# Attention rework: score layout with the two key sources as outer dimension, one bias for both, value matmuls over four query blocks at a time, with retuned pools and schedule

A Trainium2 kernel in Tile, reviewed for correctness before it was run.

## The reference

~~~python
import numpy as np
import jax
import jax.numpy as jnp
def _softmax(x, axis=-1):
    return jax.nn.softmax(x, axis=axis)
def _gelu(x):
    return jax.nn.gelu(x, approximate=True)
def _silu(x):
    return jax.nn.silu(x)
def _sigmoid(x):
    return jax.nn.sigmoid(x)
def _layernorm(x, axis=-1, eps=1e-05):
    m = jnp.mean(x, axis=axis, keepdims=True)
    v = jnp.var(x, axis=axis, keepdims=True)
    return (x - m) / jnp.sqrt(v + eps)
def _scatter_add(tgt, idx, src, axis=0):
    return tgt.at[idx].add(src)
def _segment_sum(src, seg, n):
    return jax.ops.segment_sum(src, seg, n)
kernel_name = 'mk_flamingo_gated_d1_seqx_r4_439fe1'
def setup_inputs(seed: int=0):
    np.random.seed(seed)
    _w = jnp.asarray
    def _rec_inputs():
        import jax
        import jax.numpy as jnp
        _rk = jax.random.key(seed)
        x = -0.0002928 + 1 * jax.random.normal(jax.random.fold_in(_rk, 1), (8, 256, 512), jnp.float32)
        _lenS = 256 - jax.random.randint(jax.random.fold_in(_rk, 7), (8,), 0, max(1, 256 // 4) + 1, jnp.int32)
        _lenS2 = 256 - jax.random.randint(jax.random.fold_in(_rk, 8), (8,), 0, max(1, 256 // 4) + 1, jnp.int32)
        _ctx_2048P = jax.random.normal(jax.random.fold_in(_rk, 11), (8, 16, 512), jnp.float32)
        _ctx_2048c = jax.random.dirichlet(jax.random.fold_in(_rk, 511), 0.3 * jnp.ones((16,), jnp.float32), (8, 256))
        _ctx_2048t = jnp.einsum('bsk,bkd->bsd', _ctx_2048c, _ctx_2048P)
        _ctx_2048t = _ctx_2048t * jax.lax.rsqrt(jnp.mean(jnp.square(_ctx_2048t)) + 1e-12) * 0.953939
        ctx_2048 = -1.39393e-06 + 0.999914 * (_ctx_2048t + 0.3 * jax.random.normal(jax.random.fold_in(_rk, 611), (8, 256, 512), jnp.float32))
        _g = jax.random.normal(jax.random.fold_in(_rk, 9001), (2, 1), jnp.float32)
        _g = jnp.sign(_g) * jnp.maximum(jnp.abs(_g), 1.0) + (_g == 0) * 1.0
        g_xattn = _g[0]
        g_ffn = _g[1]
        return (x, ctx_2048, g_xattn, g_ffn)
    x, ctx_2048, g_xattn, g_ffn = _rec_inputs()
    def _L0_xattn_setup():
        import jax, jax.numpy as jnp
        import numpy as np
        HID = 512
        H = 32
        HK = 8
        G = H // HK
        D = HID // H
        T = 256
        W_ATT = 64
        W_SSM = 64
        def _heads(x, n):
            B, Tt, _ = x.shape
            return x.reshape(B, Tt, n, D).transpose(0, 2, 1, 3)
        def _attend(q, k, v):
            pos = jnp.arange(T)
            rel = pos[None, :] - pos[:, None]
            slopes = jnp.power(2.0, -8.0 * jnp.arange(H, dtype=jnp.float32) / H)
            alibi = slopes[:, None, None] * rel.astype(jnp.float32)
            bias = jnp.concatenate([alibi, alibi], axis=-1)
            delta = -rel
            ssm_mask = (delta >= 0) & (delta < W_SSM)
            att_mask = (delta >= 0) & (delta < W_ATT)
            mask = jnp.concatenate([ssm_mask, att_mask], axis=-1)
            scores = jnp.einsum('bhqd,bhkd->bhqk', q, k) / np.sqrt(D).astype(np.float32)
            scores = scores + bias[None]
            scores = jnp.where(mask[None, None], scores, -jnp.inf)
            wei = jax.nn.softmax(scores, axis=-1)
            return jnp.einsum('bhqk,bhkd->bhqd', wei, v)
        key = jax.random.key(seed)
        ks = jax.random.split(key, 8)
        s = lambda fan_in: 1.0 / np.sqrt(fan_in)
        return {'hidden_states': jax.random.normal(ks[0], (2, T, HID), jnp.float32), 'ssm_states': jax.random.normal(ks[1], (2, T, HID), jnp.float32), 'Wq': jax.random.normal(ks[2], (2 * HID, HID), jnp.float32) * s(2 * HID), 'Wk': jax.random.normal(ks[3], (HID, HK * D), jnp.float32) * s(HID), 'Wv': jax.random.normal(ks[4], (HID, HK * D), jnp.float32) * s(HID), 'Wsk': jax.random.normal(ks[5], (HID, HK * D), jnp.float32) * s(HID), 'Wsv': jax.random.normal(ks[6], (HID, HK * D), jnp.float32) * s(HID), 'Wo': jax.random.normal(ks[7], (HID, HID), jnp.float32) * s(HID)}
    _L0_xattn_all = _L0_xattn_setup()
    _L0_xattn_in = {k: v for k, v in _L0_xattn_all.items() if k in ('Wq', 'Wk', 'Wv', 'Wsk', 'Wsv', 'Wo')}
    del _L0_xattn_all
    def _L0_ffn_setup():
        import jax, jax.numpy as jnp
        import numpy as np
        H = 512
        I = 256
        K = 8
        E = 128
        TOPK = 4
        EPS = 1e-08
        key = jax.random.key(seed)
        ks = jax.random.split(key, 10)
        s = 0.02
        return {'x': jax.random.normal(ks[0], (4, 512, H), jnp.float32), 'w_router': jax.random.normal(ks[1], (H, E), jnp.float32) * s, 'w_gate': jax.random.normal(ks[2], (H, K * I), jnp.float32) * s, 'w_up': jax.random.normal(ks[3], (H, K * I), jnp.float32) * s, 'w_down': jax.random.normal(ks[4], (I, H), jnp.float32) * s, 'amplitudes': jax.random.normal(ks[5], (E, K, 2), jnp.float32) * 0.1, 'expert_scale': jnp.ones((E,), jnp.float32), 'shared_w_gate': jax.random.normal(ks[6], (H, 2 * I), jnp.float32) * s, 'shared_w_up': jax.random.normal(ks[7], (H, 2 * I), jnp.float32) * s, 'shared_w_down': jax.random.normal(ks[8], (2 * I, H), jnp.float32) * s}
    _L0_ffn_all = _L0_ffn_setup()
    _L0_ffn_in = {k: v for k, v in _L0_ffn_all.items() if k in ('w_router', 'w_gate', 'w_up', 'w_down', 'amplitudes', 'expert_scale', 'shared_w_gate', 'shared_w_up', 'shared_w_down')}
    del _L0_ffn_all
    return {'x': x, 'ctx_2048': ctx_2048, 'g_xattn': g_xattn, 'g_ffn': g_ffn, 'L0_xattn_Wq': _L0_xattn_in['Wq'], 'L0_xattn_Wk': _L0_xattn_in['Wk'], 'L0_xattn_Wv': _L0_xattn_in['Wv'], 'L0_xattn_Wsk': _L0_xattn_in['Wsk'], 'L0_xattn_Wsv': _L0_xattn_in['Wsv'], 'L0_xattn_Wo': _L0_xattn_in['Wo'], 'L0_ffn_w_router': _L0_ffn_in['w_router'], 'L0_ffn_w_gate': _L0_ffn_in['w_gate'], 'L0_ffn_w_up': _L0_ffn_in['w_up'], 'L0_ffn_w_down': _L0_ffn_in['w_down'], 'L0_ffn_amplitudes': _L0_ffn_in['amplitudes'], 'L0_ffn_expert_scale': _L0_ffn_in['expert_scale'], 'L0_ffn_shared_w_gate': _L0_ffn_in['shared_w_gate'], 'L0_ffn_shared_w_up': _L0_ffn_in['shared_w_up'], 'L0_ffn_shared_w_down': _L0_ffn_in['shared_w_down']}
def reference(x, ctx_2048, g_xattn, g_ffn, L0_xattn_Wq, L0_xattn_Wk, L0_xattn_Wv, L0_xattn_Wsk, L0_xattn_Wsv, L0_xattn_Wo, L0_ffn_w_router, L0_ffn_w_gate, L0_ffn_w_up, L0_ffn_w_down, L0_ffn_amplitudes, L0_ffn_expert_scale, L0_ffn_shared_w_gate, L0_ffn_shared_w_up, L0_ffn_shared_w_down):
    import jax
    import jax.numpy as jnp
    def _L0_xattn_ref(hidden_states, ssm_states, Wq, Wk, Wv, Wsk, Wsv, Wo):
        import jax, jax.numpy as jnp
        import numpy as np
        HID = 512
        H = 32
        HK = 8
        G = H // HK
        D = HID // H
        T = 256
        W_ATT = 64
        W_SSM = 64
        def _heads(x, n):
            B, Tt, _ = x.shape
            return x.reshape(B, Tt, n, D).transpose(0, 2, 1, 3)
        def _attend(q, k, v):
            pos = jnp.arange(T)
            rel = pos[None, :] - pos[:, None]
            slopes = jnp.power(2.0, -8.0 * jnp.arange(H, dtype=jnp.float32) / H)
            alibi = slopes[:, None, None] * rel.astype(jnp.float32)
            bias = jnp.concatenate([alibi, alibi], axis=-1)
            delta = -rel
            ssm_mask = (delta >= 0) & (delta < W_SSM)
            att_mask = (delta >= 0) & (delta < W_ATT)
            mask = jnp.concatenate([ssm_mask, att_mask], axis=-1)
            scores = jnp.einsum('bhqd,bhkd->bhqk', q, k) / np.sqrt(D).astype(np.float32)
            scores = scores + bias[None]
            scores = jnp.where(mask[None, None], scores, -jnp.inf)
            wei = jax.nn.softmax(scores, axis=-1)
            return jnp.einsum('bhqk,bhkd->bhqd', wei, v)
        B = hidden_states.shape[0]
        q = _heads(jnp.concatenate([ssm_states, hidden_states], axis=-1) @ Wq, H)
        k = _heads(hidden_states @ Wk, HK)
        v = _heads(hidden_states @ Wv, HK)
        ssm_k = _heads(ssm_states @ Wsk, HK)
        ssm_v = _heads(ssm_states @ Wsv, HK)
        rep = lambda x: jnp.repeat(x, G, axis=1)
        kcat = jnp.concatenate([rep(ssm_k), rep(k)], axis=2)
        vcat = jnp.concatenate([rep(ssm_v), rep(v)], axis=2)
        o = _attend(q, kcat, vcat)
        o = o.transpose(0, 2, 1, 3).reshape(B, T, HID)
        return o @ Wo
    def _L0_ffn_ref(x, w_router, w_gate, w_up, w_down, amplitudes, expert_scale, shared_w_gate, shared_w_up, shared_w_down):
        import jax, jax.numpy as jnp
        import numpy as np
        H = 512
        I = 256
        K = 8
        E = 128
        TOPK = 4
        EPS = 1e-08
        B, S, _ = x.shape
        T = B * S
        xt = x.reshape(T, H)
        probs = jax.nn.softmax(xt @ w_router, axis=-1)
        topk_p, topk_idx = jax.lax.top_k(probs, TOPK)
        topk_w = topk_p / (jnp.sum(topk_p, axis=-1, keepdims=True) + EPS)
        gate = (xt @ w_gate).reshape(T, K, I)
        up = (xt @ w_up).reshape(T, K, I)
        basis = jax.nn.silu(gate) * up
        p = amplitudes[..., 0] ** 2 + amplitudes[..., 1] ** 2
        mix = p / (jnp.sum(p, axis=-1, keepdims=True) + EPS)
        mix_sel = mix[topk_idx]
        mixed = jnp.einsum('tek,tki->tei', mix_sel, basis)
        down = jnp.einsum('tei,ih->teh', mixed, w_down)
        coeff = topk_w * expert_scale[topk_idx]
        out = jnp.einsum('teh,te->th', down, coeff)
        shared = jax.nn.silu(xt @ shared_w_gate) * (xt @ shared_w_up) @ shared_w_down
        out = out + shared
        return out.reshape(B, S, H)
    x = x + jnp.tanh(g_xattn[0]) * _L0_xattn_ref(_layernorm(x, axis=-1), ctx_2048, L0_xattn_Wq, L0_xattn_Wk, L0_xattn_Wv, L0_xattn_Wsk, L0_xattn_Wsv, L0_xattn_Wo)
    x = x + jnp.tanh(g_ffn[0]) * _L0_ffn_ref(_layernorm(x, axis=-1), L0_ffn_w_router, L0_ffn_w_gate, L0_ffn_w_up, L0_ffn_w_down, L0_ffn_amplitudes, L0_ffn_expert_scale, L0_ffn_shared_w_gate, L0_ffn_shared_w_up, L0_ffn_shared_w_down)
    return x
_drawn_inputs = setup_inputs
def setup_inputs(seed=0):
    import zlib
    import numpy as np
    out = dict(_drawn_inputs(seed))
    spreads = {'L0_ffn_expert_scale': (1.0, 0.6)}
    factors = {'L0_ffn_w_router': 8.0,
     'L0_ffn_w_gate': 4.714,
     'L0_ffn_w_up': 4.611,
     'L0_ffn_w_down': 4.605,
     'L0_ffn_amplitudes': 8.0,
     'L0_ffn_shared_w_gate': 2.822,
     'L0_ffn_shared_w_up': 2.763,
     'L0_ffn_shared_w_down': 2.768}
    for name, (base, spread) in spreads.items():
        noise = np.random.default_rng([zlib.crc32(name.encode()), seed]).standard_normal(out[name].shape)
        drawn = base * np.exp(spread * noise) if base else spread * noise
        out[name] = jnp.asarray(drawn.astype(out[name].dtype))
    for name, factor in factors.items():
        out[name] = (out[name] * factor).astype(out[name].dtype)
    return out
~~~

## The kernel before

This version passed the check below.

~~~python
from contextlib import ExitStack
from itertools import chain
import concourse.bass as bass
import concourse.tile as tile
from concourse import mybir
from concourse._compat import with_exitstack
from concourse.masks import make_identity
F32 = mybir.dt.float32
I32 = mybir.dt.int32
AF = mybir.ActivationFunctionType
ALU = mybir.AluOpType
AX = mybir.AxisListType
P = 128
B, T, HID = 8, 256, 512
NT = T // P
NC = HID // P
H, HK, D = 32, 8, 16
G = H // HK
NPAIR = HK // 2
Q = 32
NB = T // Q
NW = 3
WIN = 64
COLS = NW * 2 * Q
NK, I = 8, 256
NK2 = NK // 2
E, TOPK = 128, 4
SI = 512
NSI = SI // P
LN_EPS, EPS = 1e-5, 1e-8
MASKED = 1e32
@with_exitstack
def gated_block(
    ctx: ExitStack,
    tc: tile.TileContext,
    x: bass.AP,
    context_t: bass.AP,
    g_xattn: bass.AP,
    g_ffn: bass.AP,
    wq: bass.AP,
    wk: bass.AP,
    wv: bass.AP,
    wsk: bass.AP,
    wsv: bass.AP,
    wo: bass.AP,
    w_router: bass.AP,
    w_gate: bass.AP,
    w_up: bass.AP,
    w_down: bass.AP,
    amplitudes: bass.AP,
    expert_scale: bass.AP,
    sw_gate: bass.AP,
    sw_up: bass.AP,
    sw_down: bass.AP,
    out: bass.AP,
):
    nc = tc.nc
    const = ctx.enter_context(tc.tile_pool(name="const", bufs=1))
    one = ctx.enter_context(tc.tile_pool(name="one", bufs=1))
    two = ctx.enter_context(tc.tile_pool(name="two", bufs=2))
    three = ctx.enter_context(tc.tile_pool(name="three", bufs=3))
    small = ctx.enter_context(tc.tile_pool(name="small", bufs=4))
    PS = bass.MemoryType.PSUM
    ps_sc = ctx.enter_context(tc.tile_pool(name="ps_sc", bufs=4, space=PS))
    ps_pj = ctx.enter_context(tc.tile_pool(name="ps_pj", bufs=1, space=PS))
    ps_tl = ctx.enter_context(tc.tile_pool(name="ps_tl", bufs=1, space=PS))
    ps_gu = ctx.enter_context(tc.tile_pool(name="ps_gu", bufs=2, space=PS))
    loaded = {}
    def load(b):
        xt = three.tile([P, NT, HID], F32, tag="x", name=f"x_{b}")
        ctT = two.tile([P, NC, T], F32, tag="ctT", name=f"ctT_{b}")
        nc.sync.dma_start(xt, x[b].rearrange("(t p) d -> p t d", p=P))
        nc.sync.dma_start(ctT, context_t[b].rearrange("(c p) t -> p c t", p=P))
        loaded[b] = xt, ctT
    def weight(src, rows, cols, name, eng):
        t = const.tile([P, rows // P, cols], F32, tag=name, name=name)
        eng.dma_start(t, src.rearrange("(c p) n -> p c n", p=P))
        return t
    load(0)
    wsk_sb = weight(wsk, HID, HK * D, "wsk", nc.scalar)
    wk_sb = weight(wk, HID, HK * D, "wk", nc.scalar)
    wq_sb = const.tile([P, 2 * NC, HID], F32, tag="wq", name="wq")
    for half, eng in enumerate((nc.scalar, nc.sync)):
        eng.dma_start(
            wq_sb[:, half * NC : (half + 1) * NC, :],
            wq[half * HID : (half + 1) * HID].rearrange("(c p) n -> p c n", p=P),
        )
    wsv_sb = weight(wsv, HID, HK * D, "wsv", nc.scalar)
    wv_sb = weight(wv, HID, HK * D, "wv", nc.sync)
    load(1)
    ident = const.tile([P, P], F32, tag="ident", name="ident")
    make_identity(nc, ident)
    neghalf = const.tile([P, NT], F32, tag="neghalf", name="neghalf")
    nc.gpsimd.memset(neghalf, -0.5)
    def norm(xt, tiles, name):
        n = len(tiles)
        stats = small.tile([P, NT, 6], F32, tag="stats", name=f"st_{name}")
        mv = small.tile([P, NT, 2], F32, tag="mv", name=f"mv_{name}")
        for j, t in enumerate(tiles):
            nc.vector.bn_stats(stats[:, j, :], xt[:, t, :])
            nc.vector.bn_aggr(mv[:, j, :], stats[:, j, :])
        veps = small.tile([P, NT], F32, tag="veps", name=f"ve_{name}")
        nc.vector.tensor_scalar(veps[:, :n], mv[:, :n, 1], LN_EPS, None, op0=ALU.add)
        rstd = small.tile([P, NT], F32, tag="rstd", name=f"rs_{name}")
        nc.gpsimd.tensor_tensor(rstd[:, :n], veps[:, :n], neghalf[:, :n], ALU.pow)
        def normed():
            xns = []
            for j, t in enumerate(tiles):
                xn = two.tile([P, HID], F32, tag="xn", name=f"xn_{name}_{t}")
                nc.vector.tensor_scalar(
                    xn, xt[:, t, :], mv[:, j, 0:1], rstd[:, j : j + 1],
                    op0=ALU.subtract, op1=ALU.mult,
                )
                xns.append(xn)
            return xns
        return normed
    def transposed(dst, src, t, name, bank):
        pt = bank([P, NC, P], f"tr_{name}_{t}")
        for c in range(NC):
            nc.tensor.transpose(pt[:, c, :], src[:, c * P : (c + 1) * P], ident)
        return lambda: nc.scalar.copy(dst[:, :, t * P : (t + 1) * P], pt)
    first_normed = norm(loaded[0][0], range(NT), "a0")()
    rows_i = const.tile([P, 1], I32, tag="rows_i", name="rows_i")
    nc.gpsimd.iota(rows_i, pattern=[[0, 1]], base=0, channel_multiplier=1)
    odd_i = const.tile([P, 1], I32, tag="odd_i", name="odd_i")
    nc.vector.tensor_scalar(
        odd_i, rows_i, D, D.bit_length() - 1, op0=ALU.bitwise_and, op1=ALU.logical_shift_right
    )
    kmask = const.tile([P, 2], F32, tag="kmask", name="kmask")
    nc.vector.tensor_copy(kmask[:, 1:2], odd_i)
    nc.vector.tensor_scalar(
        kmask[:, 0:1], kmask[:, 1:2], -1.0, 1.0, op0=ALU.mult, op1=ALU.add
    )
    dist = const.tile([P, NW * Q], F32, tag="dist", name="dist")
    slope = const.tile([P, 1], F32, tag="slope", name="slope")
    for g in range(G):
        d = dist[g * Q : (g + 1) * Q, :]
        nc.gpsimd.iota(
            d, pattern=[[-1, NW * Q]], base=WIN, channel_multiplier=1,
            allow_small_or_imprecise_dtypes=True,
        )
        nc.gpsimd.affine_select(
            out=d, in_=d, compare_op=ALU.is_ge, fill=MASKED, base=WIN,
            pattern=[[-1, NW * Q]], channel_multiplier=1,
        )
        nc.gpsimd.affine_select(
            out=d, in_=d, compare_op=ALU.is_ge, fill=MASKED, base=-1,
            pattern=[[1, NW * Q]], channel_multiplier=-1,
        )
        nc.gpsimd.memset(slope[g * Q : (g + 1) * Q, :], 2.0 ** (-8.0 * g / H))
    nbias = const.tile([P, HK, NW, 2, Q], F32, tag="nbias", name="nbias")
    for kv in range(HK):
        for s in range(2):
            nc.gpsimd.tensor_scalar(
                nbias[:, kv, :, s, :], dist.rearrange("p (w k) -> p w k", k=Q),
                slope, 2.0 ** (-8.0 * G * kv / H), op0=ALU.mult, op1=ALU.mult,
            )
    vpad = const.tile([P, NT * 2, (2 * HK + 1) * D], F32, tag="vpad", name="vpad")
    nc.gpsimd.memset(vpad.rearrange("p a n -> p (a n)"), 0.0)
    vbd = const.tile([P, P // Q, NT * 2, HK, 2 * D], F32, tag="vbd", name="vbd")
    gates = const.tile([P, 2], F32, tag="gates", name="gates")
    tg = const.tile([P, 2], F32, tag="tg", name="tg")
    wo_sb = const.tile([P, 2, 2, HID], F32, tag="wo", name="wo")
    mix = const.tile([E, NK], F32, tag="mix", name="mix")
    later = {}
    def other_weights():
        nc.sync.dma_start(gates[:, 0:1], g_xattn.partition_broadcast(P))
        nc.sync.dma_start(gates[:, 1:2], g_ffn.partition_broadcast(P))
        wo_v = wo.rearrange("(c kg r) n -> c r kg n", c=4, kg=4)
        for c in range(4):
            nc.sync.dma_start(
                wo_sb[c * 32 : (c + 1) * 32].rearrange("r kh gp n -> r (kh gp) n"), wo_v[c]
            )
        amp = const.tile([E, NK, 2], F32, tag="amp", name="amp")
        nc.sync.dma_start(amp, amplitudes)
        escale = const.tile([E, 1], F32, tag="escale", name="escale")
        nc.sync.dma_start(escale, expert_scale.rearrange("(e o) -> e o", o=1))
        later["wr"] = weight(w_router, HID, E, "wr", nc.sync)
        load_gu(0)
        load_gu(1)
        later["wd"] = weight(w_down, I, HID, "wd", nc.sync)
        later["sd"] = weight(sw_down, SI, HID, "sd", nc.sync)
        return amp, escale
    def coefficients(amp, escale):
        nc.scalar.activation(tg, gates, AF.Tanh)
        psq = const.tile([E, NK, 2], F32, tag="psq", name="psq")
        nc.gpsimd.tensor_tensor(psq, amp, amp, ALU.mult)
        nc.gpsimd.tensor_tensor(mix, psq[:, :, 0], psq[:, :, 1], ALU.add)
        msum = const.tile([E, 1], F32, tag="msum", name="msum")
        nc.vector.tensor_reduce(msum, mix, AX.X, ALU.add)
        nc.vector.tensor_scalar(msum, msum, EPS, None, op0=ALU.add)
        mrec = const.tile([E, 1], F32, tag="mrec", name="mrec")
        nc.vector.reciprocal(mrec, msum)
        nc.vector.tensor_scalar(mix, mix, mrec, escale, op0=ALU.mult, op1=ALU.mult)
        nc.vector.tensor_scalar(mix, mix, 0.5, None, op0=ALU.mult)
    wgu = {}
    PIECES = NK2 + 1
    def load_gu(i):
        if i >= B * PIECES:
            return
        k2 = i % PIECES
        for name, routed, shared in (("wg", w_gate, sw_gate), ("wu", w_up, sw_up)):
            t = two.tile([P, NC, 2 * I], F32, tag=name, name=f"{name}_{i}")
            src = routed[:, k2 * 2 * I : (k2 + 1) * 2 * I] if k2 < NK2 else shared
            nc.sync.dma_start(t, src.rearrange("(c p) n -> p c n", p=P))
            wgu[name, i] = t
    AFTER, BEFORE = 2.5, 2.0
    projected = {}
    def project(b):
        def bank(shape, name):
            pool, tag = (ps_gu, "gu") if b < 2 else (ps_pj, "pj")
            return pool.tile(shape, F32, tag=tag, name=name)
        if b > 1:
            load(b)
            yield 14.0
        xt, ctT = loaded[b]
        if b == 0:
            xns = first_normed
        else:
            normed = norm(xt, range(NT), f"a{b}")
            yield 3.0
            xns = normed()
            yield 3.0
        xnT = two.tile([P, NC, T], F32, tag="xo", name=f"xnT_{b}")
        for t in range(NT):
            evict = transposed(xnT, xns[t], t, f"x{b}", bank)
            yield AFTER
            evict()
            yield BEFORE
        kT = two.tile([P, 2, NB, 2, Q], F32, tag="kT", name=f"kT_{b}")
        pk = bank([P, 2, T], f"pk_{b}")
        for s, (w_sb, src) in enumerate(((wsk_sb, ctT), (wk_sb, xnT))):
            for c in range(NC):
                nc.tensor.matmul(
                    pk[:, s, :], lhsT=w_sb[:, c, :], rhs=src[:, c, :],
                    start=(c == 0), stop=(c == NC - 1),
                )
            yield AFTER
        for par in range(2):
            for s in range(2):
                nc.scalar.activation(
                    kT[:, par, :, s, :], pk[:, s, :].rearrange("p (b k) -> p b k", k=Q),
                    AF.Copy, scale=kmask[:, par : par + 1],
                )
        yield BEFORE
        qT = two.tile([P, NB, G, Q], F32, tag="qT", name=f"qT_{b}")
        for g in range(G):
            pq = bank([P, T], f"pq_{b}_{g}")
            for c in range(2 * NC):
                nc.tensor.matmul(
                    pq, lhsT=wq_sb[:, c, g * P : (g + 1) * P],
                    rhs=(ctT if c < NC else xnT)[:, c % NC, :],
                    start=(c == 0), stop=(c == 2 * NC - 1),
                )
                if c % NC == NC - 1:
                    yield AFTER
            nc.scalar.activation(
                qT[:, :, g, :], pq.rearrange("p (b q) -> p b q", q=Q), AF.Copy, scale=-0.25
            )
            yield BEFORE
        projected[b] = kT, qT
        pv = bank([P, NT, 2, HK * D], f"pv_{b}")
        for t in range(NT):
            for s, (w_sb, src) in enumerate(((wsv_sb, ctT), (wv_sb, xnT))):
                for c in range(NC):
                    nc.tensor.matmul(
                        pv[:, t, s, :], lhsT=src[:, c, t * P : (t + 1) * P], rhs=w_sb[:, c, :],
                        start=(c == 0), stop=(c == NC - 1),
                    )
            yield AFTER
        nc.scalar.copy(
            vpad[:, :, D:].rearrange("p a (k r) -> p a k r", r=2 * D)[:, :, :, :D],
            pv.rearrange("p t s (k d) -> p (t s) k d", d=D),
        )
        yield BEFORE
    def attention(b):
        kT, qT = projected.pop(b)
        oT = two.tile([P, 2, 2, T], F32, tag="xo", name=f"oT_{b}")
        groups = [
            (par, qb)
            for t in range(NT)
            for par in range(2)
            for qb in range(t * NB // NT, (t + 1) * NB // NT, 2)
        ]
        def first_col(qb):
            return max(0, NW - 1 - qb) * 2 * Q
        def score(i):
            par, qb0 = groups[i]
            scs = [
                ps_sc.tile([P, 2 * COLS + 2 * Q], F32, tag="sc", name=f"sc_{b}_{i}_{p}")
                for p in range(NPAIR)
            ]
            for j in range(2):
                qb = qb0 + j
                first = max(0, qb - NW + 1)
                for p in range(NPAIR):
                    rows = slice(32 * p, 32 * (p + 1))
                    nc.tensor.matmul(
                        scs[p][:, j * COLS + first_col(qb) : (j + 1) * COLS],
                        lhsT=qT[rows, qb].rearrange("p g q -> p (g q)"),
                        rhs=kT[rows, par, first : qb + 1].rearrange("p b s k -> p (b s k)"),
                        start=True, stop=True,
                    )
            return scs
        def soften(i, j, p, scs, pr, nmax, den):
            par, qb0 = groups[i]
            lo = first_col(qb0 + j)
            nc.vector.tensor_tensor_reduce(
                out=pr[:, p, lo:], in0=scs[p][:, j * COLS + lo : (j + 1) * COLS],
                in1=nbias[:, 2 * p + par].rearrange("p w s k -> p (w s k)")[:, lo:],
                scale=1.0, scalar=3.0e38, op0=ALU.add, op1=ALU.min,
                accum_out=nmax[:, p : p + 1],
            )
            nc.scalar.activation(
                pr[:, p, lo:], pr[:, p, lo:], AF.Exp,
                bias=nmax[:, p : p + 1], scale=-1.0, accum_out=den[:, p : p + 1],
            )
        def divide(i, j, pr, den):
            lo = first_col(groups[i][1] + j)
            rden = small.tile([P, NPAIR], F32, tag="rden", name=f"rd_{b}_{i}_{j}")
            nc.vector.reciprocal(rden, den)
            for p in range(NPAIR):
                nc.gpsimd.tensor_scalar(
                    pr[:, p, lo:], pr[:, p, lo:], rden[:, p : p + 1], 1.0,
                    op0=ALU.mult, op1=ALU.mult,
                )
        def turn(i, j, pr, pt):
            lo = first_col(groups[i][1] + j)
            nc.vector.transpose(pt[:, j, :, lo:], pr[:, :, lo:])
        def values(i, s, pt, scs):
            par, qb0 = groups[i]
            kbs = range(max(0, qb0 - NW + 1), qb0 + 2)
            for kb in kbs:
                lo, hi = max(kb, qb0) - qb0, min(kb + NW, qb0 + 2) - qb0
                for c in range(NPAIR):
                    for gp in range(2):
                        rows = slice(64 * gp, 64 * (gp + 1))
                        col = ((NW - 1 - qb0 - lo + kb) * 2 + s) * Q
                        at = pt[rows, lo, c, col : col + Q]
                        moving = bass.AP(
                            tensor=at.tensor, offset=at.offset,
                            ap=[list(at.ap[0]), [NPAIR * COLS - 2 * Q, hi - lo], [1, Q]],
                        )
                        nc.tensor.matmul(
                            scs[gp][
                                32 * c : 32 * (c + 1), 2 * COLS + lo * Q : 2 * COLS + hi * Q
                            ],
                            lhsT=vbd[
                                rows, kb % (P // Q), kb // (P // Q) * 2 + s, 2 * c + par, :
                            ],
                            rhs=moving,
                            start=(kb == kbs[0] and s == 0),
                            stop=(kb == kbs[-1] and s == 1),
                            skip_group_check=True,
                        )
        def take(i, scs):
            par, qb0 = groups[i]
            for gp in range(2):
                nc.scalar.copy(
                    oT[:, gp, par, qb0 * Q : (qb0 + 2) * Q], scs[gp][:, 2 * COLS :]
                )
        n = len(groups)
        prs, dens, pts = {}, {}, {}
        for u in range(2 * n + 4):
            i, j = divmod(u, 2)
            if u == 1:
                for qd in range(P // Q):
                    for g in range(G):
                        at = D * (1 - g % 2)
                        nc.sync.dma_start(
                            vbd[g * Q : (g + 1) * Q, qd].rearrange("p a k r -> p a (k r)"),
                            vpad[qd * Q : (qd + 1) * Q, :, at : at + 2 * HK * D],
                        )
            if j == 0:
                if i < n:
                    scs = score(i)
                else:
                    scs = [
                        ps_sc.tile([P, 2 * COLS + 2 * Q], F32, tag="sc", name=f"sc_{b}_{i}_{p}")
                        for p in range(2)
                    ]
            if i >= 2:
                values(i - 2, j, pts[i - 2], scs)
                if j == 1:
                    pts.pop(i - 2)
            if i < n:
                prs[u] = small.tile([P, NPAIR, COLS], F32, tag="pr", name=f"pr_{b}_{u}")
                nmax = small.tile([P, NPAIR], F32, tag="nmax", name=f"nm_{b}_{u}")
                dens[u] = small.tile([P, NPAIR], F32, tag="den", name=f"dn_{b}_{u}")
            yield 1.0
            for step, ps in enumerate(((0,), (1, 2), (3,))):
                for p in ps:
                    if i < n:
                        soften(i, j, p, scs, prs[u], nmax, dens[u])
                if step == 1 and j == 1 and i >= 2:
                    take(i - 2, scs)
                    if i - 2 == n // 2 - 1:
                        start(tail(b, 0, oT), 0.37, total=37.0)
                if step == 0 and 0 <= u - 1 < 2 * n:
                    divide((u - 1) // 2, (u - 1) % 2, prs[u - 1], dens.pop(u - 1))
                if step == 2 and 0 <= u - 2 < 2 * n:
                    if j == 0:
                        pts[i - 1] = two.tile(
                            [P, 2, NPAIR, COLS], F32, tag="pt", name=f"pt_{b}_{i - 1}"
                        )
                    turn(i - 1, j, prs.pop(u - 2), pts[i - 1])
                if u < 2 * n + 2:
                    yield 1.0 if i < n else 0.5
        start(tail(b, 1, oT), 0.37 if b > 0 else 0.30, total=37.0)
        yield 0.1
    hTs, coef = {}, {}
    def tail(b, t, oT):
        def bank(shape, name):
            return ps_tl.tile(shape, F32, tag="tl", name=name)
        n = f"{b}_{t}"
        xt, _ = loaded[b]
        yield 2.0
        po = bank([P, HID], f"po_{n}")
        for ch in range(4):
            nc.tensor.matmul(
                po, lhsT=oT[:, ch // 2, ch % 2, t * P : (t + 1) * P],
                rhs=wo_sb[:, ch % 2, ch // 2, :], start=(ch == 0), stop=(ch == 3),
            )
        yield 4.5
        nc.vector.scalar_tensor_tensor(
            out=xt[:, t, :], in0=po, scalar=tg[:, 0:1], in1=xt[:, t, :],
            op0=ALU.mult, op1=ALU.add,
        )
        normed = norm(xt, [t], f"f{b}")
        yield 2.5
        (xn,) = normed()
        yield 3.0
        if t == 0:
            hTs[b] = two.tile([P, NC, T], F32, tag="hT", name=f"hT_{b}")
        hT = hTs[b]
        evict = transposed(hT, xn, t, f"f{b}", bank)
        yield 3.0
        evict()
        yield 1.5
        pl = bank([P, E], f"pl_{n}")
        for c in range(NC):
            nc.tensor.matmul(
                pl, lhsT=hT[:, c, t * P : (t + 1) * P], rhs=later["wr"][:, c, :],
                start=(c == 0), stop=(c == NC - 1),
            )
        yield 3.5
        nmax = small.tile([P, 1], F32, tag="rnm", name=f"rnm_{n}")
        nc.vector.tensor_reduce(nmax, pl, AX.X, ALU.max, negate=True)
        prob = two.tile([P, E + 4], F32, tag="prob", name=f"prob_{n}")
        nc.gpsimd.memset(prob[:, E:], -1.0)
        den = small.tile([P, 1], F32, tag="rdn", name=f"rdn_{n}")
        nc.scalar.activation(prob[:, :E], pl, AF.Exp, bias=nmax, scale=1.0, accum_out=den)
        yield 2.5
        rden = small.tile([P, 1], F32, tag="rrd", name=f"rrd_{n}")
        nc.vector.reciprocal(rden, den)
        nc.vector.tensor_scalar(prob[:, :E], prob[:, :E], rden, None, op0=ALU.mult)
        top = small.tile([P, 8], F32, tag="top", name=f"top_{n}")
        nc.vector.max(out=top, in_=prob[:, :E])
        tsum = small.tile([P, 1], F32, tag="tsum", name=f"tsum_{n}")
        nc.vector.tensor_reduce(tsum, top[:, :TOPK], AX.X, ALU.add)
        nc.vector.memset(top[:, TOPK:], -1.0)
        rest = two.tile([P, E + 4], F32, tag="rest", name=f"rest_{n}")
        nc.vector.match_replace(out=rest, in_to_replace=top, in_values=prob, imm_value=0.0)
        sel = rest[:, :E]
        nc.vector.tensor_sub(sel, prob[:, :E], sel)
        nc.vector.tensor_scalar(tsum, tsum, EPS, None, op0=ALU.add)
        rts = small.tile([P, 1], F32, tag="rts", name=f"rts_{n}")
        nc.vector.reciprocal(rts, tsum)
        yield 4.0
        pst = bank([P, P], f"pst_{n}")
        nc.tensor.transpose(pst, sel, ident)
        yield 3.0
        selT = one.tile([P, P], F32, tag="selT", name=f"selT_{n}")
        nc.scalar.copy(selT, pst)
        yield 1.5
        pc = bank([P, NK], f"pc_{n}")
        nc.tensor.matmul(pc, lhsT=selT, rhs=mix, start=True, stop=True)
        yield 3.0
        cf = small.tile([P, NK], F32, tag="cf", name=f"cf_{n}")
        nc.vector.tensor_scalar(cf, pc, rts, None, op0=ALU.mult)
        coef[b, t] = cf
        yield 0.0
    def feed_forward(b):
        hT = hTs[b]
        xt, _ = loaded.pop(b)
        late = None
        mixed = [one.tile([P, I], F32, tag=f"mixed{t}", name=f"mixed_{b}_{t}") for t in range(NT)]
        order = [(0, 0), (1, 0), (0, 1), (1, 1), (2, 0), (2, 1), (3, 0), (3, 1)]
        for k2, t in order:
            i = b * PIECES + k2
            n = f"{b}_{t}_{k2}"
            gate = ps_gu.tile([P, 2 * I], F32, tag="gu", name=f"gu_{n}_0")
            up = None
            for name in ("wg", "wu"):
                w_sb = wgu[name, i]
                if name == "wu":
                    up = ps_gu.tile([P, 2 * I], F32, tag="gu", name=f"gu_{n}_1")
                for c in range(NC):
                    nc.tensor.matmul(
                        gate if up is None else up, lhsT=hT[:, c, t * P : (t + 1) * P],
                        rhs=w_sb[:, c, :], start=(c == 0), stop=(c == NC - 1),
                    )
                if name == "wg":
                    if late is not None:
                        late()
                        late = None
                    yield 3.5
            th = two.tile([P, 2 * I], F32, tag="th", name=f"th_{n}")
            nc.scalar.activation(th, gate, AF.Tanh, scale=0.5)
            nc.vector.scalar_tensor_tensor(
                out=th, in0=th, scalar=1.0, in1=gate, op0=ALU.add, op1=ALU.mult
            )
            def late(t=t, k2=k2, th=th, up=up):
                nc.vector.tensor_mul(th, th, up)
                for j in range(2):
                    k = 2 * k2 + j
                    part, cf = th[:, j * I : (j + 1) * I], coef[b, t][:, k : k + 1]
                    if k == 0:
                        nc.vector.tensor_scalar(mixed[t], part, cf, None, op0=ALU.mult)
                    else:
                        nc.vector.scalar_tensor_tensor(
                            out=mixed[t], in0=part, scalar=cf, in1=mixed[t],
                            op0=ALU.mult, op1=ALU.add,
                        )
            if t == 1:
                load_gu(i + 2)
            yield 3.5
        i = b * PIECES + NK2
        shT = one.tile([P, NSI, T], F32, tag="shT", name=f"shT_{b}")
        mTs, pm = [], None
        for ic in range(NSI):
            pg = ps_gu.tile([P, 2, T], F32, tag="gu", name=f"ps_{b}_{ic}")
            for j, name in enumerate(("wg", "wu")):
                for c in range(NC):
                    nc.tensor.matmul(
                        pg[:, j, :], lhsT=wgu[name, i][:, c, ic * P : (ic + 1) * P],
                        rhs=hT[:, c, :], start=(c == 0), stop=(c == NC - 1),
                    )
            late()
            def late(ic=ic, pg=pg):
                th = two.tile([P, 2 * I], F32, tag="th", name=f"sth_{b}_{ic}")
                nc.scalar.activation(th[:, :T], pg[:, 0, :], AF.Tanh, scale=0.5)
                nc.vector.scalar_tensor_tensor(
                    out=th[:, :T], in0=th[:, :T], scalar=1.0, in1=pg[:, 0, :],
                    op0=ALU.add, op1=ALU.mult,
                )
                nc.vector.scalar_tensor_tensor(
                    out=shT[:, ic, :], in0=th[:, :T], scalar=0.5, in1=pg[:, 1, :],
                    op0=ALU.mult, op1=ALU.mult,
                )
            if pm is not None:
                mTs.append(one.tile([P, 2, P], F32, tag=f"mT{t}", name=f"mT_{b}_{t}"))
                nc.scalar.copy(mTs[t], pm)
                pm = None
            yield 3.5
            t = ic - (NSI - NT) + 1
            if 0 <= t < NT:
                pm = ps_pj.tile([P, 2, P], F32, tag="pj", name=f"pm_{b}_{t}")
                for j in range(2):
                    nc.tensor.transpose(pm[:, j, :], mixed[t][:, j * P : (j + 1) * P], ident)
        late()
        load_gu(i + 2)
        for t in range(NT):
            n = f"{b}_{t}"
            po = ps_gu.tile([P, HID], F32, tag="gu", name=f"pd_{n}")
            for j in range(2):
                nc.tensor.matmul(
                    po, lhsT=mTs[t][:, j, :], rhs=later["wd"][:, j, :],
                    start=(j == 0), stop=False,
                )
            for ic in range(NSI):
                nc.tensor.matmul(
                    po, lhsT=shT[:, ic, t * P : (t + 1) * P], rhs=later["sd"][:, ic, :],
                    start=False, stop=(ic == NSI - 1),
                )
            yield 5.0
            nc.vector.scalar_tensor_tensor(
                out=xt[:, t, :], in0=po, scalar=tg[:, 1:2], in1=xt[:, t, :],
                op0=ALU.mult, op1=ALU.add,
            )
            nc.sync.dma_start(out[b, t * P : (t + 1) * P, :], xt[:, t, :])
    active = []
    now = [0.0]
    def start(gen, length, at=None, total=8.0):
        active.append([now[0] if at is None else at, gen, length / total])
    def run(until):
        while active:
            item = min(active, key=lambda a: a[0])
            if item[0] >= until:
                return
            now[0] = item[0]
            cost = next(item[1], None)
            if cost is None:
                active.remove(item)
            else:
                item[0] += cost * item[2]
    with tc.manual_schedule():
        chunks = chain(project(0), project(1))
        while 0 not in projected:
            next(chunks)
        coef_in = other_weights()
        now[0] = -0.11
        for k, _ in enumerate(attention(0)):
            slot, at = divmod(k, 4)
            if at == 0 or (at == 2 and slot < 9):
                next(chunks, None)
            if k == 24:
                coefficients(*coef_in)
            if at % 2 == 0 and active:
                next(active[0][1], None)
        for _ in chunks:
            pass
        for b in range(B):
            run(float(b) if b > 0 else -0.1)
            start(feed_forward(b), b + 1.0 - now[0], total=80.5)
            if b + 1 < B:
                start(attention(b + 1), 0.90, at=b + 0.01, total=71.0)
            if b + 2 < B:
                start(project(b + 2), 0.71, at=b + 0.005, total=71.0)
        run(float(B + 1))
_INS = [
    "x", "ctx_2048", "g_xattn", "g_ffn",
    "L0_xattn_Wq", "L0_xattn_Wk", "L0_xattn_Wv", "L0_xattn_Wsk", "L0_xattn_Wsv", "L0_xattn_Wo",
    "L0_ffn_w_router", "L0_ffn_w_gate", "L0_ffn_w_up", "L0_ffn_w_down",
    "L0_ffn_amplitudes", "L0_ffn_expert_scale",
    "L0_ffn_shared_w_gate", "L0_ffn_shared_w_up", "L0_ffn_shared_w_down",
]
def kernel(**inputs):
    import numpy as np
    import concourse.bacc as bacc
    from concourse.bass_utils import run_bass_kernel_spmd
    nc = bacc.Bacc("TRN2", target_bir_lowering=False, num_devices=1)
    arrays, args = {}, []
    for name in _INS:
        a = np.asarray(inputs[name])
        if name == "L0_xattn_Wq":
            a = a.reshape(-1, HK, G, D).transpose(0, 2, 1, 3).reshape(a.shape)
        if name == "ctx_2048":
            a = a.transpose(0, 2, 1)
        a = np.ascontiguousarray(a)
        arrays[f"in_{name}"] = a
        args.append(
            nc.dram_tensor(f"in_{name}", a.shape, mybir.dt.from_np(a.dtype), kind="ExternalInput").ap()
        )
    args.append(nc.dram_tensor("out_0", (B, T, HID), F32, kind="ExternalOutput").ap())
    with tile.TileContext(nc) as tc:
        gated_block(tc, *args)
    r = run_bass_kernel_spmd(nc, [arrays], core_ids=[0])
    return r.results[0]["out_0"]
~~~

## The change

The score columns are reordered from (window, source, key) to (source, window, key), so that `kT` is stored as plain rows and one `nbias` row serves both key sources through a stride-0 dimension. The value products are batched over a whole 128-query tile: `pt` holds four query blocks, each matmul moves up to 96 columns, and two PSUM copies evict 128 columns each. Pool sizes are adjusted to pay for the larger `pt`. Projection of a later batch starts ten units further into the period at the same rate.

~~~diff
--- before.py
+++ after.py
@@ -20,9 +20,9 @@
 Q = 32
 NB = T // Q
 NW = 3
 WIN = 64
-COLS = NW * 2 * Q
+COLS = 2 * NW * Q
 NK, I = 8, 256
 NK2 = NK // 2
 E, TOPK = 128, 4
 SI = 512
@@ -147,15 +147,13 @@
             out=d, in_=d, compare_op=ALU.is_ge, fill=MASKED, base=-1,
             pattern=[[1, NW * Q]], channel_multiplier=-1,
         )
         nc.gpsimd.memset(slope[g * Q : (g + 1) * Q, :], 2.0 ** (-8.0 * g / H))
-    nbias = const.tile([P, HK, NW, 2, Q], F32, tag="nbias", name="nbias")
+    nbias = const.tile([P, HK, NW * Q], F32, tag="nbias", name="nbias")
     for kv in range(HK):
-        for s in range(2):
-            nc.gpsimd.tensor_scalar(
-                nbias[:, kv, :, s, :], dist.rearrange("p (w k) -> p w k", k=Q),
-                slope, 2.0 ** (-8.0 * G * kv / H), op0=ALU.mult, op1=ALU.mult,
-            )
+        nc.gpsimd.tensor_scalar(
+            nbias[:, kv], dist, slope, 2.0 ** (-8.0 * G * kv / H), op0=ALU.mult, op1=ALU.mult
+        )
     vpad = const.tile([P, NT * 2, (2 * HK + 1) * D], F32, tag="vpad", name="vpad")
     nc.gpsimd.memset(vpad.rearrange("p a n -> p (a n)"), 0.0)
     vbd = const.tile([P, P // Q, NT * 2, HK, 2 * D], F32, tag="vbd", name="vbd")
     gates = const.tile([P, 2], F32, tag="gates", name="gates")
@@ -211,9 +209,9 @@
             pool, tag = (ps_gu, "gu") if b < 2 else (ps_pj, "pj")
             return pool.tile(shape, F32, tag=tag, name=name)
         if b > 1:
             load(b)
-            yield 14.0
+            yield 24.0
         xt, ctT = loaded[b]
         if b == 0:
             xns = first_normed
         else:
@@ -226,9 +224,9 @@
             evict = transposed(xnT, xns[t], t, f"x{b}", bank)
             yield AFTER
             evict()
             yield BEFORE
-        kT = two.tile([P, 2, NB, 2, Q], F32, tag="kT", name=f"kT_{b}")
+        kT = two.tile([P, 2, 2, T], F32, tag="kT", name=f"kT_{b}")
         pk = bank([P, 2, T], f"pk_{b}")
         for s, (w_sb, src) in enumerate(((wsk_sb, ctT), (wk_sb, xnT))):
             for c in range(NC):
                 nc.tensor.matmul(
@@ -238,10 +236,9 @@
             yield AFTER
         for par in range(2):
             for s in range(2):
                 nc.scalar.activation(
-                    kT[:, par, :, s, :], pk[:, s, :].rearrange("p (b k) -> p b k", k=Q),
-                    AF.Copy, scale=kmask[:, par : par + 1],
+                    kT[:, par, s, :], pk[:, s, :], AF.Copy, scale=kmask[:, par : par + 1],
                 )
         yield BEFORE
         qT = two.tile([P, NB, G, Q], F32, tag="qT", name=f"qT_{b}")
         for g in range(G):
@@ -281,66 +278,74 @@
             for t in range(NT)
             for par in range(2)
             for qb in range(t * NB // NT, (t + 1) * NB // NT, 2)
         ]
-        def first_col(qb):
-            return max(0, NW - 1 - qb) * 2 * Q
+        def seen(row, qb):
+            return row.rearrange("p (s k) -> p s k", s=2)[:, :, max(0, NW - 1 - qb) * Q :]
         def score(i):
             par, qb0 = groups[i]
             scs = [
-                ps_sc.tile([P, 2 * COLS + 2 * Q], F32, tag="sc", name=f"sc_{b}_{i}_{p}")
+                ps_sc.tile([P, 2 * COLS + P], F32, tag="sc", name=f"sc_{b}_{i}_{p}")
                 for p in range(NPAIR)
             ]
             for j in range(2):
                 qb = qb0 + j
                 first = max(0, qb - NW + 1)
                 for p in range(NPAIR):
                     rows = slice(32 * p, 32 * (p + 1))
                     nc.tensor.matmul(
-                        scs[p][:, j * COLS + first_col(qb) : (j + 1) * COLS],
+                        seen(scs[p][:, j * COLS : (j + 1) * COLS], qb),
                         lhsT=qT[rows, qb].rearrange("p g q -> p (g q)"),
-                        rhs=kT[rows, par, first : qb + 1].rearrange("p b s k -> p (b s k)"),
+                        rhs=kT[rows, par, :, first * Q : (qb + 1) * Q],
                         start=True, stop=True,
                     )
             return scs
         def soften(i, j, p, scs, pr, nmax, den):
             par, qb0 = groups[i]
-            lo = first_col(qb0 + j)
+            part = seen(pr[:, p, :], qb0 + j)
+            n = part.shape[2]
+            bias = nbias[:, 2 * p + par, NW * Q - n :]
             nc.vector.tensor_tensor_reduce(
-                out=pr[:, p, lo:], in0=scs[p][:, j * COLS + lo : (j + 1) * COLS],
-                in1=nbias[:, 2 * p + par].rearrange("p w s k -> p (w s k)")[:, lo:],
+                out=part, in0=seen(scs[p][:, j * COLS : (j + 1) * COLS], qb0 + j),
+                in1=bass.AP(
+                    tensor=bias.tensor, offset=bias.offset,
+                    ap=[list(bias.ap[0]), [0, 2], [1, n]],
+                ),
                 scale=1.0, scalar=3.0e38, op0=ALU.add, op1=ALU.min,
                 accum_out=nmax[:, p : p + 1],
             )
             nc.scalar.activation(
-                pr[:, p, lo:], pr[:, p, lo:], AF.Exp,
-                bias=nmax[:, p : p + 1], scale=-1.0, accum_out=den[:, p : p + 1],
+                part, part, AF.Exp, bias=nmax[:, p : p + 1], scale=-1.0,
+                accum_out=den[:, p : p + 1],
             )
         def divide(i, j, pr, den):
-            lo = first_col(groups[i][1] + j)
             rden = small.tile([P, NPAIR], F32, tag="rden", name=f"rd_{b}_{i}_{j}")
             nc.vector.reciprocal(rden, den)
             for p in range(NPAIR):
+                part = seen(pr[:, p, :], groups[i][1] + j)
                 nc.gpsimd.tensor_scalar(
-                    pr[:, p, lo:], pr[:, p, lo:], rden[:, p : p + 1], 1.0,
-                    op0=ALU.mult, op1=ALU.mult,
-                )
-        def turn(i, j, pr, pt):
-            lo = first_col(groups[i][1] + j)
-            nc.vector.transpose(pt[:, j, :, lo:], pr[:, :, lo:])
-        def values(i, s, pt, scs):
-            par, qb0 = groups[i]
-            kbs = range(max(0, qb0 - NW + 1), qb0 + 2)
+                    part, part, rden[:, p : p + 1], 1.0, op0=ALU.mult, op1=ALU.mult
+                )
+        def turn(u, pr, pt):
+            qb = groups[u // 2][1] + u % 2
+            lo = max(0, NW - 1 - qb) * Q
+            nc.vector.transpose(
+                pt[:, u % 4].rearrange("p c (s k) -> p (c s) k", s=2)[:, :, lo:],
+                pr.rearrange("p c (s k) -> p (c s) k", s=2)[:, :, lo:],
+            )
+        def values(m, s, pt, scs):
+            par, qb0 = groups[2 * m]
+            kbs = range(max(0, qb0 - NW + 1), qb0 + P // Q)
             for kb in kbs:
-                lo, hi = max(kb, qb0) - qb0, min(kb + NW, qb0 + 2) - qb0
+                lo, hi = max(kb, qb0) - qb0, min(kb + NW - qb0, P // Q)
                 for c in range(NPAIR):
                     for gp in range(2):
                         rows = slice(64 * gp, 64 * (gp + 1))
-                        col = ((NW - 1 - qb0 - lo + kb) * 2 + s) * Q
+                        col = (s * NW + NW - 1 - qb0 - lo + kb) * Q
                         at = pt[rows, lo, c, col : col + Q]
                         moving = bass.AP(
                             tensor=at.tensor, offset=at.offset,
-                            ap=[list(at.ap[0]), [NPAIR * COLS - 2 * Q, hi - lo], [1, Q]],
+                            ap=[list(at.ap[0]), [NPAIR * COLS - Q, hi - lo], [1, Q]],
                         )
                         nc.tensor.matmul(
                             scs[gp][
                                 32 * c : 32 * (c + 1), 2 * COLS + lo * Q : 2 * COLS + hi * Q
@@ -352,13 +357,13 @@
                             start=(kb == kbs[0] and s == 0),
                             stop=(kb == kbs[-1] and s == 1),
                             skip_group_check=True,
                         )
-        def take(i, scs):
-            par, qb0 = groups[i]
+        def take(m, scs):
+            par, qb0 = groups[2 * m]
             for gp in range(2):
                 nc.scalar.copy(
-                    oT[:, gp, par, qb0 * Q : (qb0 + 2) * Q], scs[gp][:, 2 * COLS :]
+                    oT[:, gp, par, qb0 * Q : qb0 * Q + P], scs[gp][:, 2 * COLS :]
                 )
         n = len(groups)
         prs, dens, pts = {}, {}, {}
         for u in range(2 * n + 4):
@@ -375,36 +380,36 @@
                 if i < n:
                     scs = score(i)
                 else:
                     scs = [
-                        ps_sc.tile([P, 2 * COLS + 2 * Q], F32, tag="sc", name=f"sc_{b}_{i}_{p}")
+                        ps_sc.tile([P, 2 * COLS + P], F32, tag="sc", name=f"sc_{b}_{i}_{p}")
                         for p in range(2)
                     ]
-            if i >= 2:
-                values(i - 2, j, pts[i - 2], scs)
-                if j == 1:
-                    pts.pop(i - 2)
+            m = i // 2 - 1 if i >= 3 and i % 2 else None
+            if m is not None:
+                values(m, j, pts[m], scs)
             if i < n:
-                prs[u] = small.tile([P, NPAIR, COLS], F32, tag="pr", name=f"pr_{b}_{u}")
+                prs[u] = three.tile([P, NPAIR, COLS], F32, tag="pr", name=f"pr_{b}_{u}")
                 nmax = small.tile([P, NPAIR], F32, tag="nmax", name=f"nm_{b}_{u}")
                 dens[u] = small.tile([P, NPAIR], F32, tag="den", name=f"dn_{b}_{u}")
             yield 1.0
             for step, ps in enumerate(((0,), (1, 2), (3,))):
                 for p in ps:
                     if i < n:
                         soften(i, j, p, scs, prs[u], nmax, dens[u])
-                if step == 1 and j == 1 and i >= 2:
-                    take(i - 2, scs)
-                    if i - 2 == n // 2 - 1:
+                if step == 1 and j == 1 and m is not None:
+                    take(m, scs)
+                    if m == n // 4 - 1:
                         start(tail(b, 0, oT), 0.37, total=37.0)
                 if step == 0 and 0 <= u - 1 < 2 * n:
                     divide((u - 1) // 2, (u - 1) % 2, prs[u - 1], dens.pop(u - 1))
                 if step == 2 and 0 <= u - 2 < 2 * n:
-                    if j == 0:
-                        pts[i - 1] = two.tile(
-                            [P, 2, NPAIR, COLS], F32, tag="pt", name=f"pt_{b}_{i - 1}"
+                    k = (u - 2) // 4
+                    if (u - 2) % 4 == 0:
+                        pts[k] = two.tile(
+                            [P, P // Q, NPAIR, COLS], F32, tag="pt", name=f"pt_{b}_{k}"
                         )
-                    turn(i - 1, j, prs.pop(u - 2), pts[i - 1])
+                    turn(u - 2, prs.pop(u - 2), pts[k])
                 if u < 2 * n + 2:
                     yield 1.0 if i < n else 0.5
         start(tail(b, 1, oT), 0.37 if b > 0 else 0.30, total=37.0)
         yield 0.1
@@ -458,9 +463,9 @@
         nc.vector.max(out=top, in_=prob[:, :E])
         tsum = small.tile([P, 1], F32, tag="tsum", name=f"tsum_{n}")
         nc.vector.tensor_reduce(tsum, top[:, :TOPK], AX.X, ALU.add)
         nc.vector.memset(top[:, TOPK:], -1.0)
-        rest = two.tile([P, E + 4], F32, tag="rest", name=f"rest_{n}")
+        rest = one.tile([P, E + 4], F32, tag="rest", name=f"rest_{n}")
         nc.vector.match_replace(out=rest, in_to_replace=top, in_values=prob, imm_value=0.0)
         sel = rest[:, :E]
         nc.vector.tensor_sub(sel, prob[:, :E], sel)
         nc.vector.tensor_scalar(tsum, tsum, EPS, None, op0=ALU.add)
@@ -615,9 +620,9 @@
             start(feed_forward(b), b + 1.0 - now[0], total=80.5)
             if b + 1 < B:
                 start(attention(b + 1), 0.90, at=b + 0.01, total=71.0)
             if b + 2 < B:
-                start(project(b + 2), 0.71, at=b + 0.005, total=71.0)
+                start(project(b + 2), 0.81, at=b + 0.005, total=81.0)
         run(float(B + 1))
 _INS = [
     "x", "ctx_2048", "g_xattn", "g_ffn",
     "L0_xattn_Wq", "L0_xattn_Wk", "L0_xattn_Wv", "L0_xattn_Wsk", "L0_xattn_Wsv", "L0_xattn_Wo",
~~~

## The check

The check is the build for the chip, then a run in the instruction-level simulator with its race detector on. The run must end, and the outputs must be finite and agree with the reference within bounds. The ways it can end:

A. it passes
B. a data race: two accesses to the same memory (SBUF, PSUM or DRAM) that nothing orders, a PSUM bank conflict among them
C. a semaphore race: a wait that different increments can meet, or an increment or clear that is not ordered with a wait and can change what the wait sees
D. deadlock or hang: instructions wait on each other for ever, whether the build finds the cycle, the simulator stops, or the run times out
E. NaN or inf turns up in an output or on the way
F. wrong values: finite, but they differ from the reference by more than the check allows
G. a read of memory that was never written or still holds another tile's data, or an access out of bounds
H. the build refuses the kernel: no space, an operand or instruction that the hardware rules do not allow, or a check of the builder such as low-precision accumulation
I. the chip stops the program with an error

## The review, before the run

**Score layout.** For `qb=0`, `seen` gives two runs of 32 columns, and `kT[rows, par, :, first * Q : (qb + 1) * Q]` gives [32, 2, 32]. For `qb>=2` both are [.., 2, 96]. `soften` uses `nbias[..., NW * Q - n :]`, the same windows, broadcast over the source. The unwritten score columns are never read, because `divide` and `turn` slice the same way. Safe.

**Values indexing.** Query block `qb0+lo` holds key block `kb` at window `kb-qb0-lo+2`, so `col` is right. The next block lies 768-32 elements further, which is `NPAIR * COLS - Q`. For `qb0=4`, `kb=2..7` gives lo/hi 0-1, 0-2, 0-3, 1-4, 2-4, 3-4. Every (block, window) read was transposed. Safe.

**PSUM bits.** The tile is 384+128 = 512 fp32, exactly one bank. The first value matmul may cover only some columns. By the Trainium skill's PSUM page, its start flag clears the bits of the whole bank in its quadrant, so later matmuls overwrite the uncovered columns and add elsewhere. The old code also relied on this (`qb0=2`, `kb=0`). Both `score` halves are issued before `values`. Safe.

**Attention buffers.**
- `pr` with 3 slots: `prs[u-3]` is turned in trip u-1, before `prs[u]` is written.
- `pt` with 2 slots: `pts[k]` is filled in u=4k+2..4k+5 and read in 4k+6 and 4k+7; `pts[k+2]` starts at 4k+10.
- `m` takes 0..3 at i=3,5,7,9, and `take` at u=19 is reached.
- The two `sc` tiles made at i=8 are never written, so they should take no slot.
- `rest` with one slot: the two tails use it about 0.3 period apart.

**SBUF.** The sum is about 72.3K const, 9.2K one, 107.6K two, 21.5K three and 1.9K small, or about 212.5K bytes. The limit is about 208 KiB, or about 212,800. It is tight but seems to fit.

**The `pj` bank (least trust).** `ps_pj` has `bufs=1`. `project(b)` for b>=2 uses it, and so does `pm` in `feed_forward`. The delay moves the projection into the `pm` window:
- `project(b+2)` starts at b+0.005 and runs at 0.01 per unit. With `yield 24.0`, `pv` is written at units 74 and 76.5 and read by the `vpad` copy at unit 79. That is b+0.745, b+0.770 and b+0.795.
- `feed_forward(b)` reaches its first `pm` at unit 63 of 80.5. For b>=1 it starts within about 0.01 of b, so `pm` falls near b+0.781.
- For b=0 it starts at -0.11, so `pm` falls at -0.11 + 1.11*63/80.5 = 0.759.
- The old `yield 14.0` put `pv` at 0.645 to 0.695, clear of both.

In period 0 the traced order is therefore `pv_2` t=0 matmuls, `pm` transposes, `pv_2` t=1 matmuls, `vpad` copy. `pm` needs the only slot, which `pv_2` keeps until matmuls that stand behind `pm` on the tensor engine.

In later periods the `pm` transposes wait for the `vpad` copy on the scalar engine. That copy is queued behind `nc.scalar.copy(mTs[t], pm)`, which waits for those transposes. Either way it is a cycle if `tc.manual_schedule()` keeps each engine in code order, as the hand-timed generators imply.

The passing version already has one mild inversion on `tl`: `po` of tail 1 at 0.930 against `cf` of tail 0 at 0.933. That wait runs from the tensor engine to the vector engine only and closes no loop, so it does not show that work on one engine may be swapped. If the scheduler may move ready work past a blocked instruction, the kernel survives.

**Other shared tags under the shift.**
- `xn`: the projection holds it 0.275-0.350, the tails 0.00-0.03 and 0.683-0.713. No overlap.
- `xo`: `xnT` is first written at 0.33 and `oT` at 0.39; two slots are enough.
- `vpad` is rewritten at 0.795, long after the `vbd` DMAs at u=1.
- `projected` is set at 0.745, before the next attention at 1.01.

**Numerics.** Unchanged: same negated scores, min and exp.

Chances: A 26%, B 2%, C 1%, D 60%, E 1%, F 3%, G 2%, H 4%, I 1%.

Forecast: D

## The result

The version deadlocked.

~~~text
DeadlockException: Deadlock detected!
Tile wg_6_2247 (needed by I-2248, InstDMACopy from kernel.py::203) is waiting for a slot of tag 'wg' of pool 'two' (bufs=2); all of that tag's slots are held by wg_4_1678, wg_5_1897.
Tile pm_0_0_2101 (needed by I-2102, InstMatmult from kernel.py::565) is waiting for a slot of tag 'pj' of pool 'ps_pj' (bufs=1); all of that tag's slots are held by pv_2_2079.
If the tiles on a line above must be live at the same time, raise bufs= for their tag or give some of them another tag.
  line 651, in kernel: with tile.TileContext(nc) as tc:
~~~

## The repair

A later version passed the same check. Against the failing version:

~~~diff
--- before.py
+++ after.py
@@ -202,7 +202,7 @@
             src = routed[:, k2 * 2 * I : (k2 + 1) * 2 * I] if k2 < NK2 else shared
             nc.sync.dma_start(t, src.rearrange("(c p) n -> p c n", p=P))
             wgu[name, i] = t
-    AFTER, BEFORE = 2.5, 2.0
+    AFTER, BEFORE = 2.0, 1.6
     projected = {}
     def project(b):
         def bank(shape, name):
@@ -376,15 +376,15 @@
                             vbd[g * Q : (g + 1) * Q, qd].rearrange("p a k r -> p a (k r)"),
                             vpad[qd * Q : (qd + 1) * Q, :, at : at + 2 * HK * D],
                         )
+            m = i // 2 - 1 if i >= 3 and i % 2 else None
             if j == 0:
                 if i < n:
                     scs = score(i)
-                else:
+                elif m is not None:
                     scs = [
                         ps_sc.tile([P, 2 * COLS + P], F32, tag="sc", name=f"sc_{b}_{i}_{p}")
                         for p in range(2)
                     ]
-            m = i // 2 - 1 if i >= 3 and i % 2 else None
             if m is not None:
                 values(m, j, pts[m], scs)
             if i < n:
@@ -621,7 +621,7 @@
             if b + 1 < B:
                 start(attention(b + 1), 0.90, at=b + 0.01, total=71.0)
             if b + 2 < B:
-                start(project(b + 2), 0.81, at=b + 0.005, total=81.0)
+                start(project(b + 2), 0.73, at=b + 0.005, total=71.0)
         run(float(B + 1))
 _INS = [
     "x", "ctx_2048", "g_xattn", "g_ffn",
~~~

## Which parts matter

Each of these was run through the same check:

- only the part of the repair at lines 205 to 205 (from `AFTER, BEFORE = 2.5, 2.0`) of the failing version: passed the check
- only the part of the repair at lines 379 to 379 (from `if j == 0:`) of the failing version: deadlocked, as before
- only the part of the repair at lines 382 to 382 (from `else:`) of the failing version: deadlocked, as before
- only the part of the repair at lines 624 to 624 (from `start(project(b + 2), 0.81, at=b + 0.005, total=81.0)`) of the failing version: deadlocked, as before

## Why

The fault is a changed position in code order on the one-slot tag `pj` of `ps_pj`. Two generators share it: `project(b)` for b >= 2, through `bank`, and `feed_forward`, through `pm = ps_pj.tile(...)`. `run` interleaves them by their yield costs, so those numbers decide the order in which the code is written.

The line that moved it is `yield 24.0`, formerly `yield 14.0`. The pair `0.81` and `total=81.0` keeps the old rate of 0.01 per unit, so every later step of the projection comes 10 units, or 0.10 of a period, later.

In period 0, `project(2)` starts at 0.005. Its `pv_2` steps stand at units 74, 76.5 and 79:
- t=0 matmuls at 0.745
- t=1 matmuls at 0.770
- `vpad` copy at 0.795

`feed_forward(0)` starts at -0.11 and runs at 1.11/80.5 per unit. It reaches its first `pm` at unit 63, which is 0.759.

The code order is therefore:
1. `pv_2` is first written by its t=0 matmuls and takes the slot.
2. The transposes into `pm_0_0` are issued on the tensor engine, then the ic=2 shared matmuls and, on the scalar engine, `nc.scalar.copy(mTs[t], pm)`.
3. The t=1 matmuls into `pv_2` are issued on the tensor engine.
4. `nc.scalar.copy(vpad...)` reads `pv_2` for the last time.

The holder `pv_2` precedes the waiter `pm_0_0`. `pm_0_0` waits for the release of `pv_2`, which comes after step 4, and step 4 needs step 3. Step 3 stands behind the blocked transposes on the tensor engine. The scalar engine closes a second loop, because step 4 also stands behind the copy out of `pm`. The second `Tile` line of the message names exactly this pair.

The `wg` line is a consequence. `wg_4` is the shared gate weight of batch 0, and it precedes `wg_5` and `wg_6`. `wg_6` comes from `load_gu(i + 2)` with i = 4, after the `ic` loop. It needs the slot of `wg_4`, whose last readers are the ic=2 and ic=3 matmuls, behind the stuck transposes. More `wg` slots would not free `pj`.

**Repair.** `AFTER, BEFORE = 2.0, 1.6` alone passed. It puts the `pv` steps at units 65.2, 67.2 and 69.2. At the unchanged rate of 0.01 these are 0.657, 0.677 and 0.697, so the `vpad` copy precedes the first `pm` at 0.759. With the new rate 0.73/71 as well, the copy is at about 0.716, still ahead.

The line with `0.73` and `total=71.0` alone deadlocked. With the old costs it slows the projection: `pv_2` falls at 0.766 and 0.792 and its copy at 0.817. The first `pm` (0.759) now goes ahead, but the second, at unit 66.5 or 0.807, falls between the t=1 matmuls and the copy. That gives the scalar-engine loop. The tool text of that run is not shown, so the tile it names is inferred.

The edits to `m` and to `elif m is not None:` have nothing to do with this; the two parts that were tried alone each deadlocked. The tiles they avoid at i=8 are never written, and a tile takes its slot at its first write.

The repair removes the cycle rather than hiding it, since the hold on `pj` now ends before `pm` is issued. It does so by timing numbers with a margin of about 0.04 to 0.06 of a period. Restoring `yield 14.0` in this layout, or giving `pm` a bank of its own, was not run.

For b = 1 to 5, `pm` falls near b+0.781, between the t=1 matmuls and the `vpad` copy. The arithmetic predicts the scalar-engine loop there too, but the printed message shows only period 0.

## On a chip

The build stops, so no program reaches a chip. If this order were emitted with the waits it needs, it should hang there too: the Trainium skill's PSUM page says matmuls start in program order and the scalar queue is strict FIFO, and each loop needs work that stands behind a blocked instruction on one of those engines. This was not run.

## The review in hindsight

The review was right in letter and in cause. The deciding step was to turn yield costs into times for both users of `ps_pj`: "`pv` is written at units 74 and 76.5 and read by the `vpad` copy at unit 79", set against `pm` at "-0.11 + 1.11*63/80.5 = 0.759".

It then wrote out the four-step code order of period 0 and found the tensor-engine loop, which is the `pv_2` and `pm_0_0` pair in the message. It also separated this from the `tl` inversion in the passing version, by noting that a wait from the tensor engine to the vector engine alone closes no loop. That kept it from excusing the new order because an old inversion had passed.

The doubt it kept was whether `tc.manual_schedule()` holds each engine to code order; the deadlock answers that for this case. It did not foresee the `wg` line, which only follows from the same block.

## What to carry to other kernels

When the code order comes from hand-set costs, any change of a delay or rate must be followed by recomputing, for every one-slot tag, when each user first writes the slot and when its last read is issued. If another user's first write falls between those two points, check whether any of the holder's remaining work stands, on any engine, behind the waiter or behind work that needs the waiter. The run here that slowed the rate alone still deadlocked; by the arithmetic, the hold moved onto the next user. In a message with several waiting tiles, find the pair that closes the loop before raising a slot count.
